# A change to a kernel

A Trainium2 kernel in raw Bass. Each change is traced through the code before it is run; then its result is given, and at the end why.

## The inputs

From the reference program:

~~~python
kernel_name = 'mk_macaron_d2_jaxref_r8_512e28'
~~~

The reference program's inputs, by name, type and shape:

~~~text
L0_attn_x: float32 [2, 512, 256]
L0_attn_Wq: float32 [256, 256]
L0_attn_bq: float32 [256]
L0_attn_Wk: float32 [64, 256]
L0_attn_bk: float32 [64]
L0_attn_Wv: float32 [64, 256]
L0_attn_bv: float32 [64]
L0_attn_Wo: float32 [256, 256]
L0_attn_bo: float32 [256]
L0_ffn_classifier_w: float32 [12, 256]
L0_ffn_e_score_correction_bias: float32 [12]
L0_ffn_gate_w: float32 [8, 128, 256]
L0_ffn_up_w: float32 [8, 128, 256]
L0_ffn_down_w: float32 [8, 256, 128]
L1_attn_W_qkvz: float32 [256, 12288]
L1_attn_W_ba: float32 [256, 64]
L1_attn_conv_weight: float32 [8192, 1, 4]
L1_attn_A_log: float32 [32]
L1_attn_dt_bias: float32 [32]
L1_attn_norm_weight: float32 [128]
L1_attn_W_out: float32 [4096, 256]
L1_ffn_gate_w: float32 [256, 8]
L1_ffn_gate_b: float32 [8]
L1_ffn_fc1_w: float32 [8, 256, 1024]
L1_ffn_fc1_b: float32 [8, 1024]
L1_ffn_fc2_w: float32 [8, 1024, 256]
L1_ffn_fc2_b: float32 [8, 256]
L1_ffn_alpha: float32 [8]
~~~

## The kernel

This version passes the check below. Parts that the changes do not touch are left out, as marked.

~~~python
from contextlib import ExitStack, contextmanager
import numpy as np
import concourse.bass as bass
from concourse import mybir
ALU = mybir.AluOpType
ACT = mybir.ActivationFunctionType
F32 = mybir.dt.float32
U32 = mybir.dt.uint32
BF16 = mybir.dt.bfloat16
AX_X = mybir.AxisListType.X
P = 128
BANK = 512
B, T, D = 2, 512, 256
# ... lines 14 to 24 left out
HK, HV, DK = 16, 32, 128
GRP = HV // HK
C = 64
NCH = T // C
# ... lines 29 to 131 left out
def moe_zero(nc, m, tag, clsT, bias, gateT, upT, downT, iota_in):
    with ExitStack() as ctx:
# ... lines 134 to 152 left out
        silu = [sb(f"silu{s}", [P, BANK]) for s in range(2)]
# ... lines 154 to 182 left out
        def _(act):
# ... lines 184 to 186 left out
            with act.Fori(0, STEPS) as i:
                for u in range(UNITS):
                    act.wait_ge(gu_ready, i * UNITS + (u + 1))
                    act.wait_ge(h_ready, i * UNITS + (u - 1 + H_FREE))
                    nc.scalar.activation(silu[u % 2][:], gate_b[u % 2], ACT.Silu).then_inc(silu_ready, 1)
# ... lines 192 to 226 left out
        def _(dve):
# ... lines 228 to 250 left out
            def hidden(i, u):
                dve.wait_ge(silu_ready, i * UNITS + (u + 1))
                dve.wait_ge(y_ready, i * 2 * UNITS + (2 * u - 2 + Y_FREE))
                nc.vector.tensor_tensor(h[u % 2][:], silu[u % 2][:], up_b[u % 2], ALU.mult).then_inc(h_ready, 1)
            def accumulate(i, u):
                half = u % 2
                dve.wait_ge(acc_done, i * 2 * UNITS + (2 * u + A_FREE))
                for p in range(2):
                    dve.wait_ge(y_ready, i * 2 * UNITS + (2 * u + p + 1 + Y_FREE))
                    for q in range(2):
                        t = half * HT + 2 * p + q
                        last = nc.vector.scalar_tensor_tensor(
# ... lines 263 to 885 left out
            pe.wait_ge(cum_c, 1)
            cum = cf[:, :, K_CUM, :]
            for n, sel in enumerate((last, last0, last1)):
                pe.matmul(ps[:, 3 + n, 0:HK * NBC], sel[:], cum, start=True, stop=True).then_inc(last_r, 1)
        @block.scalar
        def _(act):
            ln.scalar(act, [ps[:, 4], ps[:, 5]])
            act.wait_ge(az, 1)
            nc.scalar.activation(e[:], z[:], ACT.Abs).then_inc(abs_r, 1)
            act.wait_ge(loaded, 16 * LOADS)
            nc.scalar.activation(neg_a[:], neg_a[:], ACT.Exp).then_inc(expd, 1)
            nc.scalar.activation(braw[:], braw[:], ACT.Exp, scale=-1.0).then_inc(expd, 1)
            act.wait_ge(abs_r, 1)
            nc.scalar.activation(e[:], e[:], ACT.Exp, scale=-1.0).then_inc(expd, 1)
            act.wait_ge(lnd, 1)
            nc.scalar.activation(u[:], u[:], ACT.Ln).then_inc(lnd, 1)
            act.wait_ge(args, 4)
            for k in (K_GE, K_KD, K_GL, K_GL + 1):
                nc.scalar.activation(cf[:, :, k, :], cf[:, :, k, :], ACT.Exp).then_inc(args, 1)
        @block.vector
        def _(dve):
            ln.vector(dve)
            chain = Chain(dve, chain_sem)
            dve.wait_ge(ba_ready, 1)
            dve.wait_ge(loaded, 16 * LOADS)
            for h in range(GRP):
                for j in range(2):
                    src = ps[h * C:(h + 1) * C, j, :].rearrange("p (n k v) -> p k n v", k=HK, v=2 * GRP)
                    rows, cols = slice(h * C, (h + 1) * C), slice(8 * j, 8 * j + 8)
                    chain(nc.vector.tensor_copy(braw[rows, :, cols], src[:, :, :, h]))
                    chain(nc.vector.tensor_tensor(z[rows, :, cols], src[:, :, :, GRP + h],
                                                  dt[rows, :, None].broadcast_to([C, HK, 8]), ALU.add))
            nc.vector.tensor_scalar(t1[:], z[:], 0.0, None, ALU.max).then_inc(az, 1)
            dve.wait_ge(expd, 3)
            chain(nc.vector.tensor_scalar(braw[:], braw[:], 1.0, None, ALU.add))
            chain(nc.vector.reciprocal(cf[:, :, K_BETA, :], braw[:]))
            chain(nc.vector.tensor_scalar(cf[:, :, K_NBETA, :], cf[:, :, K_BETA, :], -1.0, None, ALU.mult))
            chain(nc.vector.tensor_scalar(neg_a[:], neg_a[:], -1.0, None, ALU.mult))
            chain(nc.vector.tensor_scalar(u[:], e[:], 1.0, None, ALU.add))
            nc.vector.tensor_scalar(um1[:], u[:], -1.0, None, ALU.add).then_inc(lnd, 1)
            dve.wait_ge(lnd, 2)
            chain(nc.vector.tensor_scalar(z[:], um1[:], 0.0, None, ALU.is_equal))
            chain(nc.vector.tensor_tensor(z[:], z[:], e[:], ALU.mult))
            chain(nc.vector.tensor_scalar(um1[:], um1[:], 1e-30, None, ALU.max))
            chain(nc.vector.reciprocal(um1[:], um1[:]))
            chain(nc.vector.tensor_tensor(e[:], e[:], um1[:], ALU.mult))
            chain(nc.vector.tensor_tensor(u[:], u[:], e[:], ALU.mult))
            chain(nc.vector.tensor_tensor(u[:], u[:], z[:], ALU.add))
            chain(nc.vector.tensor_tensor(u[:], u[:], t1[:], ALU.add))
            nc.vector.tensor_tensor(g[:], u[:], neg_a[:, :, None].broadcast_to([P, HK, NBC]), ALU.mult).then_inc(g_r, 1)
            dve.wait_ge(cum_r, 1)
            grid = lambda bank: ps[:, bank, 0:HK * NBC].rearrange("p (k n) -> p k n", k=HK)
            nc.vector.tensor_copy(cf[:, :, K_CUM, :], grid(2)).then_inc(cum_c, 1)
            dve.wait_ge(last_r, 3)
            dve.wait_ge(cum_c, 1)
            chain(nc.vector.tensor_tensor(t1[:], grid(3), cf[:, :, K_CUM, :], ALU.subtract))
            clip = lambda out, in_: nc.vector.tensor_scalar(out, in_, -CLIP, CLIP, ALU.max, ALU.min)
            clip(cf[:, :, K_KD, :], t1[:]).then_inc(args, 1)
            clip(cf[:, :, K_GE, :], cf[:, :, K_CUM, :]).then_inc(args, 1)
            clip(cf[:, :, K_GL, :], grid(4)).then_inc(args, 1)
            clip(cf[:, :, K_GL + 1, :], grid(5)).then_inc(args, 1)
            dve.wait_ge(args, 8)
            chain(nc.vector.tensor_scalar(cf[:, :, K_NGE, :], cf[:, :, K_GE, :], -1.0, None, ALU.mult))
TILES_N = 6
W_COL = (1, 0, 2, 3, 4, 5)
CONV_COL = (1, 0, 2, 3)
(C_BETA2, C_NBETA2, C_KNORM, C_QEPS) = range(KINDS, KINDS + 4)
def prepare_order(j):
# ... lines 954 to 960 stand in the diff
    yield ("lower", j, c)
def pair_order(done, build, front, extra=[[]] * 8):
    def both(name, *a):
        return [(name, build[0], build[1] + n, *a) for n in range(2)] if build else []
    def ahead(n, name):
        return [(name, front[0], front[1] + n)] if front else []
    def through(n, name):
        return [(name, done[0], done[1] + n)] if done else []
    yield from through(0, "read_state")
    yield from both("start")
    yield from both("z", 0)
    yield from extra[0]
    yield from through(0, "new_values")
    yield from both("e", 0)
    yield from extra[1]
    yield from both("z", 1)
    yield from through(0, "update")
    yield from both("e", 1)
    yield from extra[2]
    yield from through(1, "read_state")
    yield from both("z", 2)
    yield from ahead(0, "turn")
    yield from through(1, "new_values")
    yield from both("e", 2)
    yield from ahead(0, "gram")
    yield from extra[3]
    yield from through(1, "update")
    yield from ahead(0, "decay")
    yield from both("z", 3)
    yield from ahead(1, "turn")
    yield from extra[4]
    yield from both("e", 3)
    yield from ahead(1, "gram")
    yield from extra[5]
    yield from ahead(1, "decay")
    yield from both("z", 4)
    yield from extra[6]
    yield from both("e", 4)
    yield from ahead(0, "lower")
    yield from extra[7]
def early_order(j):
    return [[("proj", j, 0, "A")], [("proj", j, 1, "C")], [], [("proj", j, 2, "A"), ("tap", j, 0, 0)],
            [("proj", j, 3, "C"), ("tap", j, 0, 1)], [], [], []]
def body_order(last):
    for j in range(2):
        prep = not (last and j == 1)
        early = early_order(j + 2) if not last else [[]] * 8
        q = j + 1
        PR = lambda n, bank: [("proj", q, n, bank)] if prep else []
        TP = lambda u, *ns: [("tap", q, u, n) for n in ns] if prep else []
        SL = lambda *us: [("silu", q, u) for u in us] if prep else []
        NM = lambda *ns: [("norms", q, n) for n in ns] if prep else []
        OUT = lambda name, *ns: [(name, j, n) for n in ns]
        yield from pair_order((j, 0), (j, 2), (j, 4), [
            TP(0, 2), PR(4, "C") + TP(0, 3), [], PR(5, "A") + TP(1, 0), TP(1, 1), PR(6, "A") + SL("k0"),
# ... lines 1016 to 1024 stand in the diff
               + OUT("project_out", 1, 2, 3)]
        yield from pair_order((j, 6), (q, 0) if prep else None, (q, 2) if prep else None,
                              [x + y for x, y in zip(early, out)])
def delta_net(nc, m, tag, W_qkvz, W_ba, conv_w, A_log, dt_bias, norm_w, W_out, table, compact):
    with ExitStack() as ctx:
        coef = ctx.enter_context(nc.sbuf_tensor(f"{tag}_coef", [P, HK, KINDS, NBC], F32))
        delta_gates(nc, m, tag + "g", W_ba, A_log, dt_bias, table, coef)
        sb = lambda name, shape, dt=F32: ctx.enter_context(nc.sbuf_tensor(f"{tag}_{name}", shape, dt))
        sem = ctx.enter_context(semaphores(nc, tag))
        ps = ctx.enter_context(nc.psum_tensor(f"{tag}_ps", [P, 8, BANK], F32))
        w = sb("w", [P, KD, NCOL])
        cw = sb("cw", [P, 4, CONV])
        wout = sb("wout", [P, GRP, D])
        nw = sb("nw", [P, 1])
        raw = sb("raw", [P, 4, B, CONV - 1 + T])
        cv = sb("cv", [P, 4, B, T])
        sq = cv[:, 0:2]
        roots = sb("roots", [P, NBC])
        recips = sb("recips", [P, NBC])
        beta_rk = sb("beta_rk", [P, NBC])
        slots = lambda name, shape: [sb(f"{name}{s}", shape) for s in range(2)]
        cf = slots("cf", [P, KINDS + 4, NBC])
        vv = slots("vv", [P, B, NCH, GRP, C])
        zt = slots("zt", [P, NCH, B, DK])
        qkkq = slots("qkkq", [P, B, NCH, 4, C])
        ones = sb("ones", [P, 1])
        eye2, cap, strict, m1, m1t = (sb(n, [P, C]) for n in ("eye2", "cap", "strict", "m1", "m1t"))
        mz = [sb(f"mz{n}", [P, C]) for n in range(LEVELS)]
        four = lambda name, n=P: [sb(f"{name}{s}", [P, B, n]) for s in range(4)]
        kdk, vt, intra, winv = four("kdk"), four("vt"), four("intra", C), four("winv", C)
        two = lambda name: [sb(f"{name}{s}", [P, B, C]) for s in range(2)]
        x0, ex, ge, bi, w0, zi, nbs = (two(n) for n in ("x0", "ex", "ge", "bi", "w0", "zi", "nbs"))
        ai = sb("ai", [P, 2, B, C])
        wt = [sb(f"wt{s}", [P, 2, B, C]) for s in range(2)]
        wv, vp, qs = (sb(n, [P, B, P]) for n in ("wv", "vp", "qs"))
        state = sb("state", [P, B, GRP, DK])
        kept = sb("kept", [P, B, GRP, DK])
        o = sb("o", [P, NCH, B, DK])
        squared = [sb(f"squared{s}", [P, 2 * B, DK]) for s in range(2)]
        ssq = sb("ssq", [P, NBC])
        rms = sb("rms", [P, NBC])
        oT = m.xn[:].rearrange("p t d -> p (t d)").rearrange("p (h b c n) -> p h b c n", h=GRP, b=B, c=NCH)
        FREE = 8
        pe_sems = "pj ss_r A_r B_r C_r D0_r Z_r E_r PK_r PQ_r V_r SP_r I_r ot_r yp".split()
        act_sems = "ev X_e sl srt A_e E_x AI_r WT_r qs_r vp_r sq_r srt2 oT_r".split()
        dve_sems = "cvd sm_r cf_r B_e X_r C_e T2_r Zi_r w_r S_r of_r ssq_r ms_r on_r y_done chain".split()
        pool_sems = "nb_r EN_r BI_r W0_r kept_r oz_r".split()
        s_ = {n: sem(n) for n in pe_sems + act_sems + dve_sems + pool_sems}
        const_loaded, w_loaded, cw_loaded, wout_loaded, pad = (sem(n) for n in (
            "const_loaded", "w_loaded", "cw_loaded", "wout_loaded", "pad"))
        block = ctx.enter_context(nc.Block())
        bank = [ps[:, n, :] for n in range(8)]
        bA, bB, bC, bF = bank[2], bank[3], bank[4], bank[7]
        bD = [bank[5], bank[6]]
        pairs = lambda t: t.rearrange("p (b n) -> p b n", b=B)
        over_b = lambda t: t[:, None, :].broadcast_to([P, B, C])
        half = lambda h: slice(h * C, (h + 1) * C)
        eye_of = lambda h: m.ident[half(h), half(h)]
        thirds = lambda bank, n: bank[:, n * P:(n + 1) * P].rearrange("p (b n) -> p b n", b=B)
        block_of = lambda bank, n, b, h: bank[half(h), n * P + b * C:n * P + (b + 1) * C]
        CONSTS = 5 + LEVELS + 1
        LOOPS = HK // 2 - 1
        def wait(eng, name, count):
            if not (isinstance(count, int) and count <= 0):
                eng.wait_ge(s_[name], count + FREE)
        def start_counts(eng, names):
            for name in names:
# ... lines 1092 to 1099 left out
                so_far.update(at_first)
            for t in body_order(True):
                step(LOOPS, *t)
        head = lambda i, j: i * 2 + j
        chunk = lambda i, j, c: i * 16 + (8 * j + c)
        pair_count = lambda i, j, c: i * 8 + (4 * j + c // 2)
        stateful = lambda i, j, c: i * 14 + (7 * j + c)
        level = lambda i, j, c, l: i * 80 + ((4 * j + c // 2) * 10 + 2 * l + c % 2)
        cols = lambda f, kind, c: f[:, kind, B * c:B * c + B][:, :, None].broadcast_to([P, B, C])
        col = lambda f, kind, c, b: f[:, kind, B * c + b:B * c + b + 1]
        part = lambda b: slice(b * P, (b + 1) * P)
        at = lambda f, b, c, n: qkkq[f][:, b, c, n:n + 2].rearrange("p k n -> p (k n)")
        q_k, k_k, k_q = (lambda f, b, c, n=n: at(f, b, c, n) for n in range(3))
        added_to_state = ps[:, 0:2, 0:2 * P].rearrange("p h (b n) -> p b h n", b=B)
        whole = lambda t, b, c: t[:, b, c].rearrange("p h n -> p (h n)")
        @block.sync
        def _(sp):
            sp.dma_start(nw[:], norm_w.rearrange("(p a) -> p a", a=1)).then_inc(const_loaded, 16)
            for tile, n in ([(eye2, H_EYE), (cap, H_CAP), (strict, H_STRICT), (m1, H_M1), (m1t, H_M1T)]
                            + [(mz[l], H_MZ + l) for l in range(LEVELS)]):
                sp.dma_start(tile[:], half_const(compact, n)).then_inc(const_loaded, 16)
            def load_in(kh):
                wait(sp, "pj", kh * 12)
                sp.dma_start(w[:], W_qkvz[:, bass.ds(kh * NCOL, NCOL)].rearrange("(k p) n -> p k n", p=P)).then_inc(w_loaded, 16)
                wait(sp, "cvd", kh * 4)
                sp.dma_start(cw[:], conv_w[bass.ds(kh, 1)].rearrange("a p c t -> p (a c) t")).then_inc(cw_loaded, 16)
            def load_out(kh):
                wait(sp, "yp", kh * 4)
                sp.dma_start(wout[:], W_out[bass.ds(kh * GRP * DK, GRP * DK), :].rearrange("(h p) d -> p h d", p=P)).then_inc(wout_loaded, 16)
            load_in(0)
            load_in(1)
            with sp.Fori(0, HK - 2) as kh:
                load_out(kh)
                load_in(kh + 2)
            load_out(HK - 2)
            load_out(HK - 1)
        @block.tensor
        def _(pe):
            so_far = {"turn": 0, "gram": 0, "lower": 0, "proj": 0, "turn_out": 0}
            last_bank = [None]
            def step(i, name, j, *a):
                kh = head(i, j)
                if name == "proj":
                    mth = a[0]
                    u, b = mth // 2, mth % 2
                    if mth == 0:
                        pe.wait_ge(w_loaded, kh * 16 + 16)
                    where = a[1]
                    wait(pe, "ev", kh * 12 + (mth if where == last_bank[0] else mth - 1))
                    last_bank[0] = where
                    if where == "A":
                        wait(pe, "A_e", i * 16 + so_far["turn"])
                        wait(pe, "AI_r", i * 8 + so_far["lower"])
                    else:
                        wait(pe, "C_e", i * 16 + so_far["gram"])
                    to = bA if where == "A" else bC
                    if u < 4:
                        for k in range(KD):
                            mm = pe.matmul(to, w[:, k, W_COL[u] * P:(W_COL[u] + 1) * P],
                                           m.xnT[:, k, b * T:(b + 1) * T], start=(k == 0), stop=(k == KD - 1))
                    else:
                        for n in range(2 * B):
                            c, b = 2 * (mth - 8) + n // B, n % B
                            for k in range(KD):
                                for h in range(GRP):
                                    mm = pe.matmul(to[half(h), part(n)], m.xnT[:, k, b * T + c * C:b * T + (c + 1) * C],
                                                   w[:, k, W_COL[4 + h] * P:(W_COL[4 + h] + 1) * P], start=(k == 0), stop=(k == KD - 1))
                    mm.then_inc(s_["pj"], 1)
# ... lines 1168 to 1174 stand in the diff
                        c, b = n // B, n % B
                        for u in range(2):
                            for h in range(GRP):
                                mm = pe.matmul(bB[h * C:(h + 1) * C, u * NBC + n:u * NBC + n + 1],
                                               sq[:, u, b, c * C:(c + 1) * C], ones[:], start=True, stop=True)
                    if quarter == 3:
                        mm.then_inc(s_["ss_r"], 1)
                elif name == "turn":
# ... lines 1183 to 1189 stand in the diff
                    wait(pe, "ev", i * 24 + so_far["proj"])
                    wait(pe, "AI_r", i * 8 + so_far["lower"])
                    for b in range(B):
                        pe.transpose(bA[:, part(b)], k_k(f, b, c), m.ident[:])
                    for b in range(B):
                        mm = pe.transpose(bA[:, part(2 + b)], whole(vv[f], b, c), m.ident[:])
                    mm.then_inc(s_["A_r"], 1)
                    wait(pe, "B_e", n)
                    wait(pe, "oT_r", i * 8 + so_far["turn_out"])
                    for b in range(B):
                        for h in range(GRP):
                            mm = pe.matmul(block_of(bB, 2, b, h), col(cf[f], K_CUM, c, b)[half(h)].broadcast_to([C, C]), eye_of(h),
                                           start=True, stop=True)
                    mm.then_inc(s_["B_r"], 1)
                elif name == "gram":
                    c, = a
                    f = j % 2
                    wait(pe, "C_e", chunk(i, j, c))
                    wait(pe, "ev", i * 24 + so_far["proj"])
                    for b in range(B):
                        mm = pe.matmul(bC[:, part(b)], k_k(f, b, c), k_q(f, b, c), start=True, stop=True)
                    mm.then_inc(s_["C_r"], 1)
                elif name == "lower":
                    c, = a
                    wait(pe, "A_e", i * 16 + so_far["turn"])
                    wait(pe, "ev", i * 24 + so_far["proj"])
                    wait(pe, "BI_r", chunk(i, j, c) + 2)
                    for n in range(2):
                        for b in range(B):
                            for h in range(GRP):
                                mm = pe.matmul(block_of(bA, n, b, h), bi[n][half(h), b, :], eye_of(h), start=True, stop=True)
                    mm.then_inc(s_["D0_r"], 1)
                elif name == "z":
                    c, l = a
                    s = c % 2
                    if l == 0:
                        wait(pe, "AI_r", pair_count(i, j, c) + 1)
                        wait(pe, "W0_r", chunk(i, j, c) + 1)
                        wait(pe, "WT_r", level(i, j, c, 0) - 1)
                    else:
                        wait(pe, "WT_r", level(i, j, c, l - 1) + 1)
                    inverse = wt[s][:, 0] if l else w0[s]
                    for b in range(B):
                        for h in range(GRP):
                            mm = pe.matmul(block_of(bD[s], 0, b, h), ai[half(h), s, b, :], inverse[half(h), b, :], start=True, stop=True)
                    mm.then_inc(s_["Z_r"], 1)
                elif name == "e":
                    c, l = a
                    s = c % 2
                    if l == 0:
                        wait(pe, "T2_r", chunk(i, j, c) + 1)
                    wait(pe, "Zi_r", level(i, j, c, l) + 1)
                    for b in range(B):
                        for h in range(GRP):
                            mm = pe.matmul(block_of(bD[s], 1, b, h), wt[s][half(h), 1, b, :], zi[s][half(h), b, :], start=True, stop=True)
                    if l < LEVELS - 1:
                        for b in range(B):
                            for h in range(GRP):
                                mm = pe.matmul(block_of(bD[s], 2, b, h), zi[s][half(h), b, :], wt[s][half(h), 1, b, :],
                                               start=True, stop=True)
                    mm.then_inc(s_["E_r"], 1)
                elif name == "read_state":
                    c, = a
                    if c:
                        f = j % 2
                        wait(pe, "S_r", stateful(i, j, c))
                        for b in range(B):
                            for h in range(GRP):
# ... lines 1258 to 1273 left out
                    right = wv if c else vt[0]
                    for b in range(B):
                        for h in range(GRP):
                            mm = pe.matmul(bF[half(h), part(b)], winv[c % 4][half(h), b, :], right[half(h), b, :], start=True, stop=True)
                    mm.then_inc(s_["V_r"], 1)
                elif name == "update":
                    c, = a
                    wait(pe, "vp_r", chunk(i, j, c) + 1)
                    if c < NCH - 1:
                        if c == 0:
                            wait(pe, "y_done", kh * 4)
                        else:
                            wait(pe, "qs_r", stateful(i, j, c))
                        for b in range(B):
                            for h in range(GRP):
                                rows = slice(h * C, (h + 1) * C)
                                mm = pe.matmul(bank[h][:, part(b)], kdk[c % 4][rows, b, :], vp[rows, b, :], start=True, stop=True)
                        mm.then_inc(s_["SP_r"], 1)
                    for b in range(B):
                        for h in range(GRP):
                            mm = pe.matmul(bF[half(h), part(2 + b)], intra[c % 4][half(h), b, :], vp[half(h), b, :],
                                           start=True, stop=True)
                    mm.then_inc(s_["I_r"], 1)
                elif name == "turn_out":
                    n, = a
                    if n == 0:
                        wait(pe, "B_e", i * 16 + so_far["turn"])
                        wait(pe, "of_r", chunk(i, j, NCH))
                    else:
                        wait(pe, "oT_r", kh * 4 + (n - 1))
                    wait(pe, "on_r", kh * 4 + (n + 1))
                    for k in range(4):
                        mm = pe.transpose((bB, bF)[n % 2][:, part(k)], o[:, 2 * n + k // B, k % B, :], m.ident[:])
                    mm.then_inc(s_["ot_r"], 1)
                elif name == "project_out":
                    n, = a
                    wait(pe, "oT_r", kh * 4 + (n + 1))
                    if n == 0:
                        pe.wait_ge(wout_loaded, kh * 16 + 16)
                    wait(pe, "y_done", kh * 4 + (n - 1))
                    for q in range(2):
                        for h in range(GRP):
                            tokens = oT[:, h].rearrange("p b c n -> p (b c n)")[:, part(n + q * NCH // 2)]
                            mm = pe.matmul(bank[n % 2][:, q * D:(q + 1) * D], tokens, wout[:, h, :], start=(h == 0), stop=(h == GRP - 1))
                    mm.then_inc(s_["yp"], 1)
            start_counts(pe, pe_sems)
            pe.wait_ge(const_loaded, 16 * CONSTS)
            pe.wait_ge(pad, 1)
            def counted(i, name, *a):
                step(i, name, *a)
                if name in so_far:
                    so_far[name] += 1
            run(pe, counted, so_far)
        @block.scalar
        def _(act):
            copy = lambda out, in_, **kw: nc.scalar.activation(out, in_, ACT.Copy, **kw)
            def step(i, name, j, *a):
                kh, f = head(i, j), j % 2
                if name == "proj":
                    mth = a[0]
                    u, b = mth // 2, mth % 2
                    wait(act, "pj", kh * 12 + (mth + 1))
                    if mth == 0:
                        wait(act, "cvd", kh * 4)
                    source = bA if a[1] == "A" else bC
                    if u < 4:
                        copy(raw[:, u, b, CONV - 1:], source).then_inc(s_["ev"], 1)
                    else:
# ... lines 1342 to 1352 stand in the diff
                    by_chunk = lambda t: t.rearrange("p (c n) -> p c n", c=NCH)
                    if what[0] == "k":
                        b = int(what[1])
                        wait(act, "cvd", kh * 4 + 1)
                        nc.scalar.activation(qkkq[f][:, b, :, 1:3], by_chunk(cv[:, 0, b])[:, :, None, :].broadcast_to([P, NCH, GRP, C]),
                                             ACT.Silu).then_inc(s_["X_e"], 1)
                        wait(act, "X_e", kh * 3 + (b + 1))
                        nc.scalar.activation(by_chunk(sq[:, 0, b]), qkkq[f][:, b, :, 1, :], ACT.Square).then_inc(s_["sl"], 1)
                    elif what == "q":
                        wait(act, "cvd", kh * 4 + 2)
                        every = cv[:, 1].rearrange("p b (c n) -> p (b c) n", c=NCH)
                        q_twice = qkkq[f][:].rearrange("p b c k n -> p (b c) k n")[:, :, 0:4:3, :]
                        nc.scalar.activation(q_twice, every[:, :, None, :].broadcast_to([P, NBC, 2, C]), ACT.Silu).then_inc(s_["X_e"], 1)
                        wait(act, "X_e", kh * 3 + 3)
                        nc.scalar.activation(sq[:, 1].rearrange("p b (c n) -> p (b c) n", c=NCH),
# ... lines 1368 to 1373 stand in the diff
                elif name == "norm_roots":
                    wait(act, "sm_r", kh + 1)
                    nc.scalar.activation(roots[:], roots[:], ACT.Sqrt).then_inc(s_["srt"], 1)
                elif name == "turn":
                    c, = a
                    n = chunk(i, j, c)
                    if c == 0:
                        wait(act, "cf_r", kh + 1)
                    wait(act, "A_r", n + 1)
                    wait(act, "I_r", n - 3)
                    for b in range(B):
                        copy(kdk[c % 4][:, b, :], bA[:, part(b)], scale=col(cf[f], K_KD, c, b))
                    for b in range(B):
                        last = copy(vt[c % 4][:, b, :], bA[:, part(2 + b)], scale=col(cf[f], C_KNORM, c, b))
                    last.then_inc(s_["A_e"], 1)
                elif name == "gram":
                    c, = a
                    n = chunk(i, j, c)
                    wait(act, "X_r", n + 1)
                    wait(act, "C_e", n - 1)
                    nc.scalar.activation(ex[c % 2][:], x0[c % 2][:], ACT.Exp).then_inc(s_["E_x"], 1)
                elif name == "lower":
                    c, = a
                    wait(act, "D0_r", pair_count(i, j, c) + 1)
                    wait(act, "Z_r", level(i, j, c, 0))
                    copy(ai[:], bA[:, 0:2 * P].rearrange("p (s b n) -> p s b n", s=2, b=B)).then_inc(s_["AI_r"], 1)
                elif name == "e":
                    c, l = a
                    s = c % 2
                    wait(act, "E_r", level(i, j, c, l) + 1)
                    if l < LEVELS - 1:
                        copy(wt[s][:], bD[s][:, P:3 * P].rearrange("p (a b n) -> p a b n", a=2, b=B)).then_inc(s_["WT_r"], 1)
                    else:
                        copy(winv[c % 4][:], thirds(bD[s], 1)).then_inc(s_["WT_r"], 1)
                elif name == "read_state":
                    c, = a
                    if c:
                        wait(act, "PQ_r", stateful(i, j, c))
                        wait(act, "of_r", chunk(i, j, c))
                        for b in range(B):
                            last = copy(qs[:, b, :], bank[1][:, part(2 + b)], scale=col(cf[f], K_GE, c, b))
                        last.then_inc(s_["qs_r"], 1)
                elif name == "new_values":
                    c, = a
                    n = chunk(i, j, c)
                    wait(act, "V_r", n + 1)
                    wait(act, "I_r", n)
                    for b in range(B):
                        last = copy(vp[:, b, :], bF[:, part(b)], scale=col(cf[f], C_BETA2, c, b))
                    last.then_inc(s_["vp_r"], 1)
                    if c % 2 and c > 1:
                        squares(i, j, (c - 3) // 2)
                elif name == "out_squares":
                    squares(i, j, NCH // 2 - 1)
                elif name == "out_norm":
                    wait(act, "ms_r", kh + 1)
                    nc.scalar.activation(rms[:], rms[:], ACT.Sqrt).then_inc(s_["srt2"], 1)
                elif name == "turn_out":
                    n, = a
                    wait(act, "ot_r", kh * 4 + (n + 1))
                    if n == 0:
                        wait(act, "yp", kh * 4)
                    for b in range(B):
                        src = (bB, bF)[n % 2].rearrange("p (c b h t) -> p b h c t", c=2, b=B, h=GRP)[:, b]
                        last = copy(oT[:, :, b, 2 * n:2 * n + 2, :], src, scale=nw[:, 0:1])
                    last.then_inc(s_["oT_r"], 1)
            def squares(i, j, n):
                kh = head(i, j)
                wait(act, "oz_r", chunk(i, j, 2 * n + 2))
                wait(act, "ssq_r", kh * 4 + (n - 1))
                nc.scalar.activation(squared[n % 2][:], o[:, 2 * n:2 * n + 2].rearrange("p c b n -> p (c b) n"),
                                     ACT.Square).then_inc(s_["sq_r"], 1)
            start_counts(act, act_sems)
            act.wait_ge(const_loaded, 16 * CONSTS)
            act.wait_ge(pad, 1)
            run(act, step)
        @block.gpsimd
        def _(pool):
            def step(i, name, j, *a):
                kh, f = head(i, j), j % 2
                if name == "turn":
                    c, = a
                    if c == 0:
                        wait(pool, "cf_r", kh + 1)
                    wait(pool, "C_e", chunk(i, j, c) - 1)
                    nc.gpsimd.tensor_tensor(nbs[c % 2][:], over_b(strict), cols(cf[f], C_NBETA2, c), ALU.mult).then_inc(s_["nb_r"], 1)
                elif name == "gram":
                    c, = a
                    s, n = c % 2, chunk(i, j, c)
                    wait(pool, "E_x", n + 1)
                    wait(pool, "nb_r", n + 1)
                    nc.gpsimd.tensor_tensor(nbs[s][:], nbs[s][:], ex[s][:], ALU.mult).then_inc(s_["EN_r"], 1)
                elif name == "decay":
                    c, = a
                    s, n = c % 2, chunk(i, j, c)
                    wait(pool, "C_e", n + 1)
                    wait(pool, "D0_r", pair_count(i, j, c))
                    nc.gpsimd.tensor_tensor(bi[s][:], ge[s][:], over_b(eye2), ALU.add).then_inc(s_["BI_r"], 1)
                    wait(pool, "BI_r", n + 1)
                    wait(pool, "Z_r", level(i, j, c, 0) - 9)
                    nc.gpsimd.tensor_tensor(w0[s][:], bi[s][:], over_b(m1t), ALU.mult).then_inc(s_["W0_r"], 1)
                elif name == "read_state":
                    c, = a
                    if 0 < c < NCH - 1:
                        wait(pool, "S_r", stateful(i, j, c))
                        last_decay = cf[f][:, K_GL:K_GL + GRP, B * c:B * c + B].rearrange("p h b -> p b h")[:, :, :, None]
                        nc.gpsimd.tensor_tensor(kept[:], state[:], last_decay.broadcast_to([P, B, GRP, DK]), ALU.mult).then_inc(s_["kept_r"], 1)
# ... lines 1481 to 1487 stand in the diff
            nc.gpsimd.memset(raw[:, :, :, 0:CONV - 1], 0.0)
            nc.gpsimd.memset(ones[:], 1.0).then_inc(pad, 1)
            pool.wait_ge(const_loaded, 16 * CONSTS)
            run(pool, step)
        @block.vector
        def _(dve):
            links = {"chain": 0}
            LINKS = 4 * (CONV - 1) + 3 + 1
            def link(instruction):
                instruction.then_inc(s_["chain"], 1)
                links["chain"] += 1
            def chained(i):
                wait(dve, "chain", i * (2 * LINKS) + links["chain"])
            def chain(i, j, instruction):
                link(instruction)
                chained(i)
            def sum_squares(kh, n):
                wait(dve, "sq_r", kh * 4 + (n + 1))
                nc.vector.tensor_reduce(ssq[:, 2 * B * n:2 * B * (n + 1)], squared[n % 2][:], AX_X, ALU.add).then_inc(s_["ssq_r"], 1)
            def step(i, name, j, *a):
                kh, f = head(i, j), j % 2
                if name == "tap":
                    u, tap = a
                    g = CONV_COL[u]
                    if tap == 0:
# ... lines 1513 to 1519 stand in the diff
                        ins = nc.vector.scalar_tensor_tensor(out=cv[:, u], in0=raw[:, u, :, tap:tap + T], scalar=cw[:, g, tap:tap + 1],
                                                             in1=cv[:, u], op0=ALU.mult, op1=ALU.add)
                    if tap < CONV - 1:
                        link(ins)
                    else:
                        ins.then_inc(s_["cvd"], 1)
                elif name == "norms" and a[0] == 3:
                    wait(dve, "ss_r", kh + 1)
                    nc.vector.tensor_scalar(roots[:], bB[:, 0:NBC], 1e-6, None, ALU.add)
                    nc.vector.tensor_scalar(cf[f][:, C_QEPS, :], bB[:, NBC:2 * NBC], 1e-6, float(DK) * 1e-6, ALU.add,
                                            ALU.mult).then_inc(s_["sm_r"], 1)
                elif name == "coefs":
                    wait(dve, "srt", kh + 1)
                    wait(dve, "I_r", chunk(i, j, 0) - 8)
                    wait(dve, "nb_r", chunk(i, j, 0) - 8)
                    nc.vector.tensor_copy(cf[f][:, 0:KINDS, :], coef[:, bass.ds(kh, 1)].rearrange("p a k n -> p (a k) n"))
                    nc.vector.tensor_copy(cf[f][:, C_KNORM, :], roots[:])
                    chain(i, j, nc.vector.reciprocal(recips[:], roots[:]))
                    chain(i, j, nc.vector.tensor_tensor(beta_rk[:], cf[f][:, K_BETA, :], recips[:], ALU.mult))
                    chain(i, j, nc.vector.tensor_tensor(cf[f][:, C_BETA2, :], beta_rk[:], recips[:], ALU.mult))
                    nc.vector.tensor_scalar(cf[f][:, C_NBETA2, :], cf[f][:, C_BETA2, :], -1.0, None, ALU.mult).then_inc(s_["cf_r"], 1)
                elif name == "turn":
                    c, = a
                    s, n = c % 2, chunk(i, j, c)
                    if c == 0:
                        wait(dve, "cf_r", kh + 1)
                    wait(dve, "B_r", n + 1)
                    wait(dve, "E_x", n - 1)
                    nc.vector.tensor_tensor(x0[s][:], thirds(bB, 2), cols(cf[f], K_CUM, c), ALU.subtract).then_inc(s_["B_e"], 1)
                    wait(dve, "B_e", n + 1)
                    nc.vector.scalar_tensor_tensor(out=x0[s][:], in0=x0[s][:], scalar=-CLIP, in1=over_b(cap),
                                                   op0=ALU.max, op1=ALU.min).then_inc(s_["X_r"], 1)
                elif name == "decay":
                    c, = a
                    s, n = c % 2, chunk(i, j, c)
                    wait(dve, "E_x", n + 1)
                    wait(dve, "C_r", n + 1)
                    wait(dve, "I_r", n - 3)
                    k_and_q = bC[:, 0:2 * P].rearrange("p (b j n) -> p b j n", b=B, j=2)
                    nc.vector.tensor_tensor(intra[c % 4][:], k_and_q[:, :, 1], ex[s][:], ALU.mult)
                    wait(dve, "EN_r", n + 1)
                    wait(dve, "BI_r", n - 1)
                    nc.vector.tensor_tensor(ge[s][:], k_and_q[:, :, 0], nbs[s][:], ALU.mult).then_inc(s_["C_e"], 1)
                elif name == "start":
                    c, = a
                    s = c % 2
                    wait(dve, "AI_r", pair_count(i, j, c) + 1)
                    wait(dve, "E_r", level(i, j, c, 0) - 1)
                    nc.vector.tensor_tensor(wt[s][:, 1], ai[:, s], over_b(m1), ALU.mult).then_inc(s_["T2_r"], 1)
                elif name == "z":
                    c, l = a
                    s = c % 2
                    wait(dve, "Z_r", level(i, j, c, l) + 1)
                    if l:
                        wait(dve, "E_r", level(i, j, c, l - 1) + 1)
                    nc.vector.tensor_tensor(zi[s][:], thirds(bD[s], 0), over_b(mz[l]), ALU.mult).then_inc(s_["Zi_r"], 1)
                elif name == "read_state":
                    c, = a
                    if c:
                        wait(dve, "PK_r", stateful(i, j, c))
                        wait(dve, "A_e", chunk(i, j, c) + 1)
                        wait(dve, "V_r", chunk(i, j, c))
                        for b in range(B):
                            last = nc.vector.scalar_tensor_tensor(out=wv[:, b, :], in0=bank[0][:, part(b)], scalar=col(cf[f], K_NGE, c, b),
                                                                  in1=vt[c % 4][:, b, :], op0=ALU.mult, op1=ALU.add)
                        last.then_inc(s_["w_r"], 1)
                elif name == "update":
# ... lines 1587 to 1673 left out
~~~

## The check

Each version is built for the chip and then run in the instruction-level simulator with its race detector on. The run must end, and the outputs must be finite and agree with the reference within bounds. A version can fail by a data race, a semaphore race, a deadlock, NaN or inf, wrong values, a read of memory that it has not written, or a refusal by the build. The simulator fills memory that was never written with NaN and refuses most reads of bytes that still belong to an earlier tile.

## Change 1, to the kernel above

~~~diff
--- before.py
+++ after.py
@@ -954,7 +954,7 @@
     for u in range(4):
         yield from [("proj", j, 2 * u, "A"), ("proj", j, 2 * u + 1, "C")] + [("tap", j, u, n) for n in range(CONV)]
     yield from [("silu", j, u) for u in ("k0", "k1", "q")] + [("proj", j, m, "AC"[m % 2]) for m in range(8, 12)]
-    yield from [("norms", j, n) for n in range(4)] + [("norm_roots", j), ("coefs", j)] + [("silu", j, u) for u in ("v0", "v1")]
+    yield from [("norms", j, n) for n in range(4)] + [("norm_roots", j), ("coefs", j)] + [("silu", j, u) for u in ("v0", "v1", "z0", "z1")]
 def front_order(j, c):
     for cc in (c, c + 1):
         yield from [("turn", j, cc), ("gram", j, cc), ("decay", j, cc)]
@@ -1016,9 +1016,9 @@
             TP(1, 2), PR(7, "C") + TP(1, 3) + SL("k1")])
         yield from pair_order((j, 2), (j, 4), (j, 6), [
             PR(8, "A") + TP(2, 0), PR(9, "C") + SL("q"), TP(2, 1), PR(10, "A") + TP(2, 2), TP(2, 3),
-            PR(11, "A") + SL("v0"), TP(3, 0) + NM(0), TP(3, 1) + NM(1, 2)])
+            PR(11, "A") + SL("v0"), TP(3, 0) + NM(0), TP(3, 1) + NM(1, 2) + SL("z0")])
         yield from pair_order((j, 4), (j, 6), (q, 0) if prep else None, [
-            TP(3, 2) + NM(3), ([("norm_roots", q)] if prep else []) + TP(3, 3),
+            TP(3, 2) + NM(3), ([("norm_roots", q)] if prep else []) + TP(3, 3) + SL("z1"),
             ([("coefs", q)] if prep else []) + SL("v1"), [], [], [], [], []])
         out = [[], [], [], [], [], [("out_squares", j)], [("out_norm", j)] + OUT("scale_out", 0, 1),
                OUT("turn_out", 0) + OUT("scale_out", 2, 3) + OUT("turn_out", 1, 2) + OUT("project_out", 0) + OUT("turn_out", 3)
@@ -1168,7 +1168,7 @@
                 elif name == "norms":
                     quarter, = a
                     if quarter == 0:
-                        wait(pe, "sl", kh * 5 + 3)
+                        wait(pe, "sl", kh * 7 + 3)
                         wait(pe, "B_e", i * 16 + so_far["turn"])
                         wait(pe, "oT_r", i * 8 + so_far["turn_out"])
                     for n in range(quarter * 4, quarter * 4 + 4):
@@ -1183,7 +1183,7 @@
                     c, = a
                     n, f = chunk(i, j, c), j % 2
                     if c == 0:
-                        wait(pe, "sl", kh * 5 + 5)
+                        wait(pe, "sl", kh * 7 + 7)
                         wait(pe, "cf_r", kh + 1)
                         wait(pe, "sm_r", kh + 1)
                     wait(pe, "A_e", n)
@@ -1342,11 +1342,10 @@
                         if mth == 8:
                             wait(act, "oz_r", chunk(i, j, 0) - 8)
                         n = mth - 8
-                        nc.scalar.activation(zt[f][:, 2 * n:2 * n + 2], source.rearrange("p (c b n) -> p c b n", c=2, b=B),
-                                             ACT.Silu).then_inc(s_["ev"], 1)
+                        copy(zt[f][:, 2 * n:2 * n + 2], source.rearrange("p (c b n) -> p c b n", c=2, b=B)).then_inc(s_["ev"], 1)
                 elif name == "silu":
                     what, = a
-                    u = {"k": 0, "q": 1, "v": 2}[what[0]]
+                    u = {"k": 0, "q": 1, "v": 2, "z": 4}[what[0]]
                     if what == "k0":
                         wait(act, "I_r", chunk(i, j, 0) - 8)
                         wait(act, "ss_r", kh)
@@ -1368,6 +1367,11 @@
                                              qkkq[f][:].rearrange("p b c k n -> p (b c) k n")[:, :, 0, :], ACT.Square).then_inc(s_["sl"], 1)
                     else:
                         h = int(what[1])
+                        if what[0] == "z":
+                            wait(act, "ev", kh * 12 + (10 + 2 * h))
+                            z_half = zt[f][:, 4 * h:4 * h + 4]
+                            nc.scalar.activation(z_half, z_half, ACT.Silu).then_inc(s_["sl"], 1)
+                            return
                         wait(act, "cvd", kh * 4 + (3 + h))
                         nc.scalar.activation(vv[f][:, :, :, h, :].rearrange("p b c n -> p (b c) n"),
                                              cv[:, 2 + h].rearrange("p b (c n) -> p (b c) n", c=NCH), ACT.Silu).then_inc(s_["sl"], 1)
@@ -1481,7 +1485,7 @@
                 elif name == "update":
                     c, = a
                     if c == 0:
-                        wait(pool, "ev", kh * 12 + 12)
+                        wait(pool, "sl", kh * 7 + 7)
                     wait(pool, "of_r", chunk(i, j, c) + 1)
                     nc.gpsimd.tensor_tensor(o[:, c], o[:, c], zt[f][:, c], ALU.mult).then_inc(s_["oz_r"], 1)
             start_counts(pool, pool_sems)
@@ -1513,7 +1517,7 @@
                         wait(dve, "ev", kh * 12 + 2 * (u + 1))
                         if u == 0:
                             dve.wait_ge(cw_loaded, kh * 16 + 16)
-                            wait(dve, "sl", kh * 5)
+                            wait(dve, "sl", kh * 7)
                         ins = nc.vector.tensor_scalar(cv[:, u], raw[:, u, :, 0:T], cw[:, g, 0:1], None, ALU.mult)
                     else:
                         chained(i)
~~~

### Trace

1. Hunks in order.
 - `prepare_order`: adds `("silu", j, "z0")` and `"z1"` after `v0`, `v1`.
 - `body_order`: adds `SL("z0")` at the end of the second pair's extra[7], and `SL("z1")` at the end of the third pair's extra[1].
 - PE `norms`: the `sl` wait goes from `kh*5+3` to `kh*7+3`.
 - PE `turn`, c==0: from `kh*5+5` to `kh*7+7`.
 - ACT `proj` 8..11: a plain Copy of bank A or C into `zt[f]` replaces Silu; it still increments `ev`.
 - ACT `silu`: the key map gains `"z": 4`.
 - ACT `silu` else branch: a `z` case waits on `ev`, applies Silu in place on `zt[f][:, 4h:4h+4]`, increments `sl`, and returns.
 - Pool `update`, c==0: waits `sl` at `kh*7+7` instead of `ev` at `kh*12+12`.
 - DVE `tap`, u==0 and tap 0: the wait goes from `sl kh*5` to `sl kh*7`.

2. Count of `sl` per head. The k0 and k1 steps each increment once, on the Square; q once, on its Square; v0 and v1 once each; z0 and z1 once each. That is 7. The X_e increments of k0, k1 and q are on another semaphore and stay 3 per head. Head 0 ends at 7, head 7 at 56, head 15 at 112, each plus `FREE` = 8. The factor 7 matches in all four printed waits.

3. Does the third increment of a head still mean that the q Square is done? In `prepare_order` the order is k0, k1, q, then v0, v1, z0, z1. In the body it is k0 (first pair, extra[5]), k1 (extra[7]), q (second pair, extra[1]), v0 (extra[5]), z0 (extra[7]), z1 (third pair, extra[1]), v1 (extra[2]). The first three are the same in both. All increments come from ACT, whose queue the Trainium skill's PSUM page describes as strict FIFO, and they ride on the activations themselves. So `kh*7+3` selects k0, k1, q. The later four come in different orders, but every other wait asks for all seven, so their order does not matter.

4. Do the `ev` numbers in the z case cover the copies it reads? `ev` rises 12 per head, mth 0..11. mth 8 writes `zt[:, 0:2]` (n=0), mth 9 writes 2:4, mth 10 writes 4:6, mth 11 writes 6:8. z0 reads 0:4 and waits `10 + 0` = 10, which is mth 9 complete. z1 reads 4:8 and waits 12, which is mth 11 complete. For head 0 the values are 10 and 12, for head 5 they are 70 and 72, for head 15 they are 190 and 192. The same-engine read after write is therefore held by an explicit semaphore, not by issue order.

5. Can ACT block itself on that wait? The increments must come from earlier ACT instructions. In `prepare_order`, proj 8..11 are yielded before the norms and the v and z silu steps. In the body, `PR(8)`, `PR(9)`, `PR(10)`, `PR(11)` sit in the second pair's extra[0], [1], [3], [5]; z0 is at extra[7] and z1 a pair later. All four copies precede on the queue. The first projections of the following head come from `early_order(j + 2)` in the fourth pair, after z1, so `ev` cannot run ahead past the meaning of 10 or 12 either.

6. Does the in-place write hit a reader of the old `zt[f]`? Besides the in-place Silu itself, only Pool `update` is printed reading `zt`. The mth 8 step still has `wait(act, "oz_r", chunk(i, j, 0) - 8)`: for head 2 this is 16-8 = 8, all of head 0, the last user of slot 0. For head 3 it is 16, all of heads 0 and 1. z0 and z1 come later on ACT, so they inherit it.

7. Pool's new wait. `wait(pool, "sl", kh * 7 + 7)` before the first product of a head requires z0 and z1 complete, and through z's own `ev` waits the four copies too. Removing the `ev` wait takes away nothing else that Pool needs: it reads `o` (held by `of_r`) and `zt`. Chunks 1..7 of the head follow on the same queue behind that wait.

8. Deadlock question at `turn`. For head q, `ahead(0, "turn")` in `pair_order((j, 4), (j, 6), (q, 0))` comes after extra[2]; z1 is in extra[1] and v1 in extra[2], so ACT has issued all seven before its own head-q `turn`. What stands between on ACT is `norm_roots`, waiting `sm_r`; that needs DVE's norms 3, which needs `ss_r`, which PE gives after `sl kh*7+3`. That count precedes v0 and z0 on ACT. No cycle closes. v1 waits `cvd kh*4+4`, from `TP(3, 3)` in extra[1], independent of z.

9. Deadlock or hazard at `tap`. `("tap", j+2, 0, 0)` is in the fourth pair of body j and waits for `(j+2)*7`, all silus of heads 0..j+1. For i=0, j=0 that is 14, with head 1's z1 and v1 issued in the third pair. For head 1 the wait is 7, given by `prepare_order(0)`. The wait protects `cv` from v0/v1 and the Squares, and seven includes those five. The caller that joins the prologue is left out; the count itself is reachable from the yielded steps.

10. Last trip. With `last` true and j=1, `prep` is False and `SL` returns an empty list, so no z step is issued for head 16. With j=0, q=1 is head 15, whose z0 and z1 do run and serve its Pool updates at 112.

11. Shapes and legality. The copy reads 512 fp32 of one bank as `[P, 2, 2, 128]` into the same shape of `zt`, unchanged apart from the function. z_half is `[P, 4, 2, 128]`, 1024 fp32 in SBUF, read and written by one identical pattern; ScalarE reads and writes SBUF. Silu after Copy in fp32 gives the same value as Silu straight from PSUM. No allocation is added.

12. Dispatch of the z names. `what` = "z0" has first letter z, is not k and not "q", so it reaches the else branch with h = 0 or 1. The map key "z" exists, so there is no lookup failure. `return` leaves the step after the increment and skips the v code. The printed PE, Pool and DVE steps have no "silu" case; part of DVE's step is left out.

13. PSUM release. Banks A and C are still freed by `ev` riding on the copy, so PE's `proj`, `turn`, `gram` and `lower` waits keep their meaning.

14. Forecast. No fault was found. The riskiest new access is the in-place Silu on `zt[f]`, between the copies and Pool's read; `wait(act, "ev", kh * 12 + (10 + 2 * h))` closes the one side and `wait(pool, "sl", kh * 7 + 7)` the other. The residual risk is an `sl` use in a left-out line. The version is expected to pass.

Verdict before the run: it passes the check (chance of passing: 94 in 100).

### Result

The version passed the check. It also gave the right result on a Trainium2 chip.

## Why change 1 passed

A near version failed with a data race:

~~~text
RaceCondition: Single-core race (core 0)
READ(dn_vv1) without proper synchronization with prior op WRITE(dn_vv1) which is Activation instruction #450, but this READ is only synchronized with Activation instructions through #449.
Prior Instruction I-24075 : ACT Activation wait:S[dn_cvd]>=16 out=[dt.float32@dn_vv1_set+64:[[2048, 128], [128, 16], [1, 64]]] in=[dt.float32@dn_cv_set+3072:[[4096, 128], [1, 1024]], 0, 1, 0] func=ActivationFunctionType.Silu  update:S[dn_sl]++1
[cut]
~~~

From that version to this one:

~~~diff
--- before.py
+++ after.py
@@ -1184,5 +1184,5 @@
                     n, f = chunk(i, j, c), j % 2
                     if c == 0:
-                        wait(pe, "sl", kh * 7 + 5)
+                        wait(pe, "sl", kh * 7 + 7)
                         wait(pe, "cf_r", kh + 1)
                         wait(pe, "sm_r", kh + 1)
~~~

The easiest place to break is the PE `turn` wait for c == 0. It guards the transpose of `whole(vv[f], b, c)`, which needs both v halves. In `body_order` the `sl` increments of a head come in the order k0, k1, q, v0, z0, z1, v1, so v1 is the seventh. `wait(pe, "sl", kh * 7 + 7)` covers it.

The near version waited for `kh * 7 + 5`, which in that order ends at z0. Its message names the write: `ActivationFunctionType.Silu` into `dn_vv1`, offset +64 (h = 1), waiting `S[dn_cvd]>=16`. The code's wait is `kh * 4 + (3 + h)` plus `FREE`: 4 + 4 + 8 = 16, so this is v1 of head 1. The message does not name the reader; it is likely the PE transpose in `turn`, synchronized only through #449 while v1 is #450.

For head 0, `prepare_order` yields v0, v1, z0, z1, so there five does cover v1. The former kernel had five increments per head and waited for `kh * 5 + 5`, which covered v1 too. The rule comes from the code: on a semaphore that one engine's in-order steps share, a count covers one of those steps only if that step lies among that many increments in every issue order; the message shows the breach.

The trace in hindsight. The forecast was right. Step 3 decided it: it lists both orders, with v1 last in the body, and rests on the later waits asking for all seven.

Step 8 is false in "What stands between on ACT is `norm_roots`": `norm_roots` stands in extra[1], ahead of z1 and v1. Between v1 and ACT's head-q `turn` comes `read_state`. Its no-cycle conclusion is unaffected.

The pass settles, for this check, step 9's doubt about the left-out caller and step 14's about an unseen `sl` use. The separate chip run gave the right result as well.

To carry over. When in-order steps are added to a semaphore that several steps share, list its increments in each issue order, prologue and loop body alike, and check that every wait's count reaches the last step whose data its reader needs.
